# A change to a kernel

A Trainium2 kernel in raw Bass. Each change is traced through the code before it is run; then its result is given, and at the end why.

## The inputs

From the reference program:

~~~python
kernel_name = 'mk_perceiver_d1_seqx_r2_40a6de'
~~~

The reference program's inputs, by name, type and shape:

~~~text
x: float32 [4, 128, 512]
ctx_1024: float32 [4, 2048, 512]
L0_xattn_Wq: float32 [512, 512]
L0_xattn_bq: float32 [512]
L0_xattn_Wk: float32 [512, 512]
L0_xattn_bk: float32 [512]
L0_xattn_Wv: float32 [512, 512]
L0_xattn_bv: float32 [512]
L0_xattn_Wo: float32 [512, 512]
L0_xattn_bo: float32 [512]
L0_attn_Wq: float32 [512, 512]
L0_attn_Wk: float32 [512, 512]
L0_attn_Wv: float32 [512, 512]
L0_attn_Eq: float32 [129, 32]
L0_attn_Ek: float32 [129, 32]
L0_attn_Ev: float32 [129, 32]
L0_ffn_Wq: float32 [512, 512]
L0_ffn_bq: float32 [512]
L0_ffn_Wk: float32 [512, 512]
L0_ffn_bk: float32 [512]
L0_ffn_Wv: float32 [512, 512]
L0_ffn_bv: float32 [512]
L0_ffn_Wp: float32 [512, 512]
L0_ffn_bp: float32 [512]
L0_ffn_Wr: float32 [15, 512]
L0_ffn_br: float32 [15]
L0_ffn_Ws: float32 [2, 512]
L0_ffn_bs: float32 [2]
L0_ffn_temperature: float32 [16, 1, 1]
L0_ffn_query_embedding: float32 [16, 1, 32]
~~~

## The kernel

This version passes the check below. Parts that the changes do not touch are left out, as marked.

~~~python
from contextlib import ExitStack
import concourse.bass as bass
import numpy as np
from concourse import mybir
F32 = mybir.dt.float32
F32R = mybir.dt.float32r
ACT = mybir.ActivationFunctionType
ALU = mybir.AluOpType
AX = mybir.AxisListType
P = 128
B = 4
D = 512
C = D // P
H = 16
HD = D // H
J = P // HD
# ... lines 17 to 22 left out
LB = 16
LG = P // LB
WIN = P + LB - 1
ROWS = J * WIN
RUN = ROWS - LB + 1
PITCH = ROWS + LB + 4
GROUP = B * LB * PITCH - LB
SIDE = B * LB
# ... lines 31 to 33 left out
SCALE = float(HD) ** -0.5
def program(nc, a, out):
    with ExitStack() as ctx:
# ... lines 37 to 47 left out
        blocks = sb("blocks", [P, G, J, P])
# ... lines 49 to 66 left out
        ev_rel = extra[:, :].rearrange("p (l d) -> p l d", d=HD)
# ... lines 68 to 71 left out
        tab = sb("tab", [P, 3, 2 * P])
# ... lines 73 to 82 left out
        w_gate = sb("w_gate", [P, C, HD])
# ... lines 84 to 88 left out
        ps = ctx.enter_context(nc.psum_tensor("ps", [P, 8, 512], F32))
# ... lines 90 to 133 left out
        def ln_bank(k, b):
            return (b, LN_BANKS[b], (4, 5, 6, 0)[b])[k]
        def ln_source(k, b):
            return (x_res[:, b, :], ps[:, OUT_BANKS[b], :], ps[:, b, :])[k]
        wq_raw, wk_raw, wv_raw = (half(0, 16 * n, 16 * n + 16) for n in range(3))
        pos_w = tab[:, 2, :]
        k_lb = v_buf[:, 0].rearrange("p b n -> p (b n)").rearrange("p (h l b) -> p h l b", h=C, b=B)
        q_lb = k_t[:, :, :].rearrange("p h (l b) -> p h l b", b=B)
        def q_rows(hg):
            spare, at = (extra, B * ROWS) if hg < 2 else (flat, 6 * B * ROWS)
# ... lines 144 to 149 stand in the diff
        ring = blocks[:, :].rearrange("p g j q -> p (g j q)")
        flat = s_buf[:, :, :, :].rearrange("p n h q -> p (n h q)")
        def staged(n):
            base = (n + 2) % SLOTS * SLOT
            return ring[:, base:base + 2 * ROWS].rearrange("p (g j w) -> p g j w", g=2, j=J)
        def slot_landed(engine, *slots):
            for slot in slots:
                n = (slot - 2) % SLOTS
                engine.wait_ge(s[f"rel_out_{n}"], 32 * len(range(n, NROUND, SLOTS)))
        def rows_of(t):
# ... lines 160 to 162 left out
        def rq_part(u):
            slot = u % 3
            if slot == 2:
                return rows_of(extra[:, 0:B * ROWS])
            return rows_of(flat[:, (C + slot) * B * ROWS:(C + slot + 1) * B * ROWS])
        def heads(t):
            return t.rearrange("p b (j w) -> p b j w", j=J)[:, :, :, 0:P]
        lg_all = flat[:, 0:G * ROWS].rearrange("p (u b j w) -> p u b j w", u=C, b=B, j=J)[:, :, :, :, 0:P]
        def lg(u):
            return flat[:, u * B * ROWS:(u + 1) * B * ROWS].rearrange("p (n w) -> p n w", w=WIN)[:, :, 0:P]
        ev_rows = v_buf[:, 1]
        def per_head(t, b):
            return t[:, :].rearrange("p (c b j o) -> p b c j o", c=C, b=B, o=1)[:, b].broadcast_to([P, C, J, HD])
        def by_head(t):
            return t.rearrange("p (c j d) -> p c j d", c=C, j=J)
# ... lines 178 to 186 left out
        names = """x_in_0 x_in_1 x_in_2 x_in_3 wq_in wk_in wv_in cols_in bv_in bo_in tab_in ctx_in_0 ctx_in_1 ctx_hi ctx_lo wq_split xq_split wkv_hi wkv_lo wraw_in wodd_in wsplit_hi wsplit_lo wo_lo wq2_lo
# ... lines 188 to 192 left out
            zero_done wkb_ev_in kf_evac kr_evac qr_evac q2_psum q2_evac k2_psum v2_psum v2_evac rel_psum rq_evac rk_evac
# ... lines 194 to 204 left out
        WEIGHTS = [("Wo1", "kv_psum", k_step(T - 1, C - 1) + 1), ("Wk2", "kv_psum", 8 * T), ("Wq2", "wo_psum", B), ("Wv2", "k2_psum", C),
                   ("Wq3", "q2_psum", C), ("Wk3", "v2_psum", B), ("Wv3", "q3_psum", B), ("Wp3", "k3_psum", C)]
        @block.sync
        def _(sp):
            def load(dst, src, name):
                sp.dma_start(dst, src).then_inc(s[name], 16)
            first, rest = slice(0, C // 2), slice(C // 2, C)
# ... lines 212 to 219 left out
            load(tab[:, :, 0:2 * P - 1], a["RelTab"], "tab_in")
# ... lines 221 to 223 left out
            def ctx_load(t):
                if t >= 2:
                    sp.wait_ge(s["ctx_hi"], C * (t - 1))
                    sp.wait_ge(s["ctx_lo"], C * (t - 1))
# ... lines 228 to 235 left out
            def weight_load(n):
                if n < 2:
                    sp.wait_ge(s["ctx_hi"], C * (T - 1 + n))
                    sp.wait_ge(s["ctx_lo"], C * (T - 1 + n))
                elif n == 3:
                    sp.wait_ge(s["av_done"], C * T)
                    sp.wait_ge(s["wsplit_hi"], 2)
                else:
                    sp.wait_ge(s["wo_lo" if n == 2 else "wsplit_lo"], C if n == 2 else n - 1)
                if n == 4:
                    sp.wait_ge(s["wq2_lo"], 1)
# ... lines 247 to 253 stand in the diff
                    src = staged(n)[side * SIDE:(side + 1) * SIDE]
                    load(dst, src.rearrange("p g j w -> p g (j w)"), f"rel_out_{n % SLOTS}")
            def rel_load(kind, u):
                for n in (4 * u + 2 * kind, 4 * u + 2 * kind + 1):
                    sp.wait_ge(s[f"rel_out_{n % SLOTS}"], 32 * (n // SLOTS + 1))
                first = (u + kind * C) * LG * GROUP + LB - 1
                rows = bass.AP(scratch.tensor, first, [[B * PITCH - 1, P], [PITCH, B], [1, RUN]])
                if kind and u == C - 1:
                    sp.wait_ge(s["wsplit_lo"], 3)
                dst = rk_part(u) if kind else rq_part(u)
                load(dst[:, :, 0:RUN], rows, f"rk_in_{u}" if kind else f"rq_in_{u}")
# ... lines 265 to 268 left out
            for u in range(C):
                if u == 3:
                    sp.wait_ge(s["lg_psum"], 1)
# ... lines 272 to 280 left out
            sp.wait_ge(s["lg_psum"], 3)
            load(ev_rel, a["EvRel"], "wkb_ev_in")
            weight_load(5)
            sp.wait_ge(s["ev2"], 4)
            load(bias3, a["bias3"].rearrange("(o n) e -> o n e", o=1).broadcast_to([P, 3, D]), "ctxb_b3_in")
            weight_load(6)
            weight_load(7)
            for b in range(B):
                sp.wait_ge(s["fin_done"], b + 1)
                sp.dma_start(out[b], x_res[:, b, :]).then_inc(s["out_done"], 16)
            sp.wait_ge(s["out_done"], 16 * B)
        @block.tensor
        def _(pe):
            mm = nc.tensor.matmul
# ... lines 295 to 297 left out
                pe.wait_ge(s["ln_done"], B * k + b + 1)
                for c in range(C):
                    last = nc.tensor.transpose(ps[:, ln_bank(k, b), c * P:(c + 1) * P], y[:, b, c * P:(c + 1) * P], ident[:])
                last.then_inc(s["tr_done"], 1)
            def proj_t(slot, bank, done, hg, low_ready=None, x_parts=x_parts):
                for n, (u, v) in enumerate(PARTS):
                    if n == 2 and low_ready is not None:
                        pe.wait_ge(s[low_ready[0]], low_ready[1])
                    for c in range(C):
# ... lines 307 to 318 stand in the diff
                    if n == 2 and low_ready is not None:
                        pe.wait_ge(s[low_ready[0]], low_ready[1])
                    for c in range(C):
                        last = mm(ps[:, bank, :], x_parts[u][:, c, b * P:(b + 1) * P], w_parts[v][:, slot, c, :],
                                  start=n + c == 0, stop=n == 2 and c == C - 1)
                last.then_inc(done, 1)
            def residual_in(b):
                if b == 0:
                    pe.wait_ge(s["xb_done"], 1)
                    pe.wait_ge(s["kv_evac"], 8 * T)
                elif b == 1:
                    pe.wait_ge(s["attn_dve"], T + 2)
                mm(ps[:, OUT_BANKS[b], :], ident[:], x_res[:, b, :], start=True, stop=False, skip_group_check=True)
            def out_term(b, c, u, v, last):
                return mm(ps[:, OUT_BANKS[b], :], ctx_parts[1][u][:, c, b * P:(b + 1) * P], w_parts[v][:, 0, c, :],
                          start=False, stop=last, skip_group_check=True)
# ... lines 335 to 351 left out
            def out_proj(slot, bank, done, b, x_parts=x_parts, low_ready=None):
                for n, (u, v) in enumerate(PARTS):
                    if n == 2 and low_ready is not None:
                        pe.wait_ge(s[low_ready], b + 1)
                    for c in range(C):
                        last = mm(ps[:, bank, :], x_parts[u][:, b, c * P:(c + 1) * P], w_parts[v][:, slot, c, :],
                                  start=n + c == 0, stop=n == 2 and c == C - 1)
                last.then_inc(done, 1)
            def weight_ready(n):
                pe.wait_ge(s["wsplit_lo"], n)
            def project_k(t, i, products=slice(0, 3 * C)):
# ... lines 363 to 371 left out
                for n in range(3 * C)[products]:
# ... lines 373 to 375 left out
                    last = mm(ps[:, k_bank(t, i), :], w_parts[v][:, 0, n % C, i * P:(i + 1) * P],
                              ctx_parts[t % 2][u][:, n % C, :], start=n == 0, stop=n == 3 * C - 1, skip_group_check=True)
                if products.stop == 3 * C:
                    last.then_inc(s["kv_psum"], 1)
            def project_v(t, b, products=slice(0, 3 * C)):
# ... lines 381 to 386 left out
                elif (t, b) == (T - 1, 3):
                    pe.wait_ge(s["kv_evac"], v_step(t, 1) + 1)
                elif v_bank(t, b) == 4:
                    pe.wait_ge(s["kv_evac"], v_step(t, b))
                elif v_bank(t, b) == 6:
# ... lines 392 to 394 left out
                for n in range(3 * C)[products]:
                    u, v = PARTS[n // C]
                    last = mm(ps[:, v_bank(t, b), :], ctx_parts[t % 2][u][:, n % C, b * P:(b + 1) * P],
                              w_parts[v][:, 1, n % C, :], start=n == 0, stop=n == 3 * C - 1, skip_group_check=True)
                if products.stop == 3 * C:
                    last.then_inc(s["kv_psum"], 1)
            def score(t, w):
# ... lines 402 to 411 left out
                for b in range(B):
                    for j in range(J):
                        rows, keys = slice(j * HD, (j + 1) * HD), slice(b * P, (b + 1) * P)
                        pair = ps[:, j, :].rearrange("p (i q v) -> p i q v", i=2, v=2)[:, b // 2, :, b % 2]
                        last = mm(pair, k_t[rows, w, keys], q_t[rows, w, keys], start=True, stop=True, skip_group_check=True)
                last.then_inc(s["s_psum"], 1)
            def attend(t, w):
# ... lines 419 to 424 left out
                elif w < 3:
# ... lines 426 to 431 left out
                bank = av_bank(t, w)
                probs = piece(t, 2 * w, 2).rearrange("p e (u i q v) -> p (e u) i q v", u=2, i=2, v=2)
                for b in range(B):
                    for j in range(J):
                        h = w * J + j
                        last = mm(ps[j * HD:(j + 1) * HD, bank, b * P:(b + 1) * P], v_of(t)[:, b, h * HD:(h + 1) * HD],
                                  probs[:, j, b // 2, :, b % 2], start=b == 0 and (opens or t == 0),
                                  stop=opens or t == T - 1, skip_group_check=True)
# ... lines 440 to 442 left out
            def head_sums(n):
                for p in range(n):
                    pe.wait_ge(s["exp_done"], 8 * (T - 1) + p + 1)
                    for u in range(2):
                        last = mm(ps[:, 1, :], ident[:], piece(T - 1, p)[:, 0, u * D:(u + 1) * D], start=p + u == 0,
                                  stop=p == n - 1 and u == 1, skip_group_check=True)
                last.then_inc(s["s_psum"], 1)
            def keep_warm(bank, n):
                for _ in range(n):
                    mm(ps[:, bank, 0:P], ident[:], ident[:], start=True, stop=True, skip_group_check=True)
            def first_keys(k, n):
# ... lines 454 to 457 left out
                elif v:
# ... lines 459 to 461 left out
                for hg in range(C):
                    for c in (2 * k, 2 * k + 1):
                        last = mm(ps[:, k_bank(0, hg), :], w_parts[v][:, 0, c, hg * P:(hg + 1) * P], x_parts[u][:, c, :],
                                  start=(k, n, c) == (0, 0, 0), stop=(k, n, c) == (1, 2, C - 1), skip_group_check=True)
                    if (k, n) == (1, 2):
                        last.then_inc(s["kv_psum"], 1)
            def query(hg, n):
# ... lines 469 to 477 left out
                elif v:
# ... lines 479 to 481 left out
                for c in range(C):
                    last = mm(ps[:, q_bank(hg), :], (wq_hi, wq_lo)[v][:, c, hg * P:(hg + 1) * P], (xq_hi, xq_lo)[u][:, c, :],
                              start=n == 0 and c == 0, stop=n == 1 and c == C - 1, skip_group_check=True)
# ... lines 485 to 502 left out
            mm(ps[:, 0, 0:2 * P - 1], r_all[0:HD, :], pos_w[0:HD, 0:2 * P - 1], start=True,
               stop=True).then_inc(s["pos_psum"], 1)
            query(0, 1)
            def gather(w):
# ... lines 507 to 509 left out
                mm(ps[:, av_bank(T - 2, w), :], ident[:], acc[:, w // 2, :], start=True, stop=False, skip_group_check=True)
# ... lines 511 to 515 left out
            project_v(0, 0, slice(0, AHEAD))
            score(0, C - 1)
            project_v(0, 0, slice(AHEAD, 3 * C))
# ... lines 519 to 522 left out
            for t in range(2, T):
                last_tile = t == T - 1
                project_k(t, 0, slice(0 if t == 2 else AHEAD, 3 * C))
# ... lines 526 to 531 left out
                project_k(t, 2, slice(0, AHEAD))
                score(t, 1)
                project_k(t, 2, slice(AHEAD, 3 * C))
# ... lines 535 to 543 left out
                else:
                    project_k(t + 1, 0, slice(0, AHEAD))
# ... lines 546 to 575 left out
            def first_keys2():
                weight_ready(1)
                pe.wait_ge(s["x1_done"], 1)
                for part in range(2):
                    pe.wait_ge(s["x_hi_done"], 2 * C + 2 * part + 2)
                    cols_b = slice(2 * part * P, 2 * part * P + 2 * P)
                    for v in range(2):
                        for c in range(C):
                            mm(ps[:, 4, cols_b], w_parts[v][:, 1, c, 0:P], x_hi[:, c, cols_b],
                               start=part + v + c == 0, stop=False, skip_group_check=True)
                pe.wait_ge(s["x_lo_done"], 2 * C)
                for c in range(C):
# ... lines 588 to 618 stand in the diff
                            r = 4 * part + 2 * g + side
# ... lines 620 to 633 stand in the diff
            def logits(u):
                pe.wait_ge(s[f"rq_in_{u}"], 16)
                if u == 0:
                    pe.wait_ge(s["kr_evac"], C)
                else:
                    pe.wait_ge(s["lg_done"], u)
                for j in (0, 2, 3, 1):
                    if u == 0 and j == 1:
                        pe.wait_ge(s["qr_evac"], C)
                    for b in range(B):
                        mm(ps[:, 4 + j, b * P:(b + 1) * P], heads(rq_part(u))[:, b, j, :], ident[:],
                           start=b == 0, stop=False, is_transpose=True, skip_group_check=True)
                for b in range(B):
                    for j in range(J):
                        rows = slice(j * HD, (j + 1) * HD)
                        last = mm(ps[:, 4 + j, b * P:(b + 1) * P], q_rows(u)[rows, b * P:(b + 1) * P],
                                  k_rows(u)[rows, b * P:(b + 1) * P], start=False, stop=True, skip_group_check=True)
                last.then_inc(s["lg_psum"], 1)
            def attention_t(u, batches=range(B)):
# ... lines 653 to 657 left out
                elif u == 2:
                    pe.wait_ge(s["v2_evac"], 3)
                elif u == C - 1:
                    pe.wait_ge(s["lg_done"], C + 1)
                for b in batches:
                    if u in (1, 2):
                        pe.wait_ge(s["at_done"], B * (u - 1) + b + 1)
                        if (u, b) == (1, 1):
                            pe.wait_ge(s["v2_evac"], 2)
                    if u == C - 1:
                        pe.wait_ge(s["exp2"], C + b)
                    for j in range(J):
# ... lines 670 to 682 stand in the diff
            logits(0)
            for n in range(14, 16):
                relative(n)
            logits(1)
            values2(0, 0)
            attention_t(0)
            logits(2)
            values2(1, 1)
            attention_t(1)
# ... lines 692 to 695 left out
            def attend2(hg):
                for b in range(B):
                    if hg == C - 1:
                        pe.wait_ge(s["at_done"], 3 * B + b + 1)
                    for j in range(J):
                        part = slice((hg * J + j) * HD, (hg * J + j + 1) * HD)
                        last = mm(ps[j * HD:(j + 1) * HD, b, hg * P:(hg + 1) * P], v_buf[:, 1, b, part],
                                  probs_t(hg)[:, b, j, :], start=hg == 0, stop=hg == C - 1, skip_group_check=True)
# ... lines 704 to 713 left out
            def attended_t(b):
                pe.wait_ge(s["av2_evac"], b + 1)
                for hg in range(C):
                    last = mm(ps[:, b, hg * P:(hg + 1) * P], k_t[:, b, hg * P:(hg + 1) * P], ident[:],
                              start=hg == 0, stop=False, is_transpose=True, skip_group_check=True)
                last.then_inc(s["av2_t"], 1)
            pe.wait_ge(s["wkb_ev_in"], 32)
            for bank in range(4):
                if bank == 1:
                    for b in range(B):
                        attended_t(b)
                for n in range(8):
                    for i in range(4):
                        l = i * HD + bank * 8 + n
                        last = mm(ps[i * HD:(i + 1) * HD, 4 + bank, n * 64:(n + 1) * 64], ev_rel[:, l, :],
                                  blocks[:, :, :, l].rearrange("p (u b) j -> p b u j", u=C), start=n == 0, stop=n == 7,
                                  skip_group_check=True)
                last.then_inc(s["ev2"], 1)
            def queries3(b):
                if b == 0:
                    weight_ready(4)
                for n, (u, v) in enumerate(PARTS):
# ... lines 736 to 743 left out
                    for c in range(C):
                        last = mm(ps[:, THIRD_BANKS[b], :], x_parts[u][:, c, b * P:(b + 1) * P], w_parts[v][:, 0, c, :],
                                  start=n + c == 0, stop=n == 2 and c == C - 1, skip_group_check=True)
                last.then_inc(s["q3_psum"], 1)
            def table_values(b):
                pe.wait_ge(s["av2_done"], b + 1)
                pe.wait_ge(s["ev_mul"], b + 1)
                mm(ps[:, b, :], ident[:], ev_rows[:, b, :], start=False, stop=True,
                   skip_group_check=True).then_inc(s["x2_psum"], 1)
            def add_zeros(n):
                for _ in range(n):
                    mm(ps[:, B - 1, 0:P], m_all[:], ident[:], start=False, stop=False, skip_group_check=True)
# ... lines 756 to 784 left out
            def logits3(u):
# ... lines 786 to 791 left out
                for b in range(B):
                    for j in range(J):
                        rows = slice(j * HD, (j + 1) * HD)
                        cols_b = slice(b * P, (b + 1) * P)
                        last = mm(ps[:, j, cols_b], q3_t[rows, u, cols_b], k_t[rows, u, cols_b], start=True, stop=True,
                                  skip_group_check=True)
                last.then_inc(s["lg3_psum"], 1)
            def attention3_t(u, batches=range(B)):
                pe.wait_ge(s["exp3"], u + 1)
                for b in batches:
# ... lines 802 to 805 left out
                    for j in range(J):
                        last = nc.tensor.transpose(ps[:, THIRD_BANKS[b], j * P:(j + 1) * P], lg3(u)[:, b * J + j, :], ident[:])
                    last.then_inc(s["at3_psum"], 1)
            def values3_sum(u):
# ... lines 810 to 813 left out
                for b in range(B):
                    for j in range(J):
                        h = u * J + j
                        last = mm(ps[j * HD:(j + 1) * HD, b, u * P:(u + 1) * P], v_buf[:, 1, b, h * HD:(h + 1) * HD],
                                  probs_t(u)[:, b, j, :], start=u == 0, stop=u == C - 1, skip_group_check=True)
                    if u == C - 1:
                        last.then_inc(s["av3"], 1)
            def gates():
                pe.wait_ge(s["ot3_done"], B)
                for hg in range(C):
                    for b in range(B):
                        last = mm(ps[b * HD:(b + 1) * HD, THIRD_BANKS[0], 0:P], w_gate[:, hg, :],
                                  k_t[:, b, hg * P:(hg + 1) * P], start=hg == 0, stop=hg == C - 1, skip_group_check=True)
# ... lines 827 to 871 left out
        def _(act):
            copy = nc.scalar.copy
# ... lines 874 to 876 left out
            def weight_hi(n):
                if n == 1:
                    act.wait_ge(s["wodd_in"], 16)
                elif n == 3:
# ... lines 881 to 884 left out
                copy(w_hi[:, n % 2], weight_raw(n)).then_inc(s["wsplit_hi"], 1)
            def ctx_split(t, b):
# ... lines 887 to 890 left out
                rows = slice(b * P, (b + 1) * P)
                copy(ctx_parts[t % 2][0][:, :, rows], raw_of(t)[:, :, rows]).then_inc(s["ctx_hi"], 1)
# ... lines 893 to 898 left out
            def v_copy(t, b):
# ... lines 900 to 902 left out
                elif t >= 2:
                    act.wait_ge(s["av_done"], C * (t - 1))
                copy(v_of(t)[:, b, :], ps[:, v_bank(t, b), :]).then_inc(s["kv_evac"], 1)
            def s_copy(t, w):
# ... lines 907 to 909 left out
                for u in range(2):
                    copy(piece(t, 2 * w + u).rearrange("p e (u n) -> p (e u) n", u=2),
                         ps[:, 2 * u:2 * u + 2, :]).then_inc(s["s_evac"], 1)
            def late_copy(t, w):
# ... lines 914 to 916 left out
                copy((late if t > 0 else acc)[:, w // 2, :], ps[:, av_bank(t, w), :]).then_inc(s["late_evac"], 1)
# ... lines 918 to 926 left out
            def first_weight_hi(k, name):
                part = slice(2 * k, 2 * k + 2)
                act.wait_ge(s[name], 16)
                copy(w_hi[:, 0, part], wk_raw[:, part]).then_inc(s["wkv_hi"], 1)
            def first_ctx_hi(k, name):
                act.wait_ge(s[name], 16)
                for c in (2 * k, 2 * k + 1):
                    copy(x_hi[:, c, :], raw[:, c, :]).then_inc(s["ctx_hi"], 1)
            def query_hi(b):
                act.wait_ge(s["tr_done"], b + 1)
                copy(xq_hi[:, :, b * P:(b + 1) * P],
# ... lines 938 to 953 left out
            copy(wq_hi[:, 0:2], wq_raw[:, 0:2]).then_inc(s["wq_split"], 1)
# ... lines 955 to 1022 left out
            def split_hi(k, b):
# ... lines 1024 to 1026 left out
                copy(x_hi[:, :, b * P:(b + 1) * P],
# ... lines 1028 to 1033 left out
            for c in range(C):
                act.wait_ge(s["av_done"], C * (T - 1) + c + 1)
                copy(odd_hi[:, c, :], ps[:, av_bank(T - 1, c), :]).then_inc(s["x_hi_done"], 1)
            def residual1(b):
                act.wait_ge(s["ln_done"], B + b + 1)
                copy(x_res[:, b, :], ps[:, OUT_BANKS[b], :]).then_inc(s["x1_done"], 1)
            for b in range(B - 1):
                ln_std(1, b)
                residual1(b)
            ln_std(1, B - 1)
            for b in range(B):
                split_hi(1, b)
# ... lines 1046 to 1060 stand in the diff
            def exp2(u):
                if u < C - 1:
                    act.wait_ge(s["sub2"], u + 1)
                    nc.scalar.activation(lg(u), lg(u), ACT.Exp, scale=SCALE).then_inc(s["exp2"], 1)
                    return
                for b in range(B):
                    if b % 2 == 0:
                        act.wait_ge(s["sub2"], C + b // 2)
                    for n in range(b * J, b * J + J):
                        last = nc.scalar.activation(lg(u)[:, n, :], lg(u)[:, n, :], ACT.Exp, scale=SCALE,
                                                    bias=rmax[:, u * H + n:u * H + n + 1])
                    last.then_inc(s["exp2"], 1)
            def at_copy(u):
                base = 0 if u < C - 1 else 4
                slot_landed(act, *((0, 1), (2, 3), (4,), (5,))[u])
                for b in range(B):
                    act.wait_ge(s["at_psum"], B * u + b + 1)
                    copy(probs_t(u)[:, b], ps[:, base + b, :].rearrange("p (j l) -> p j l", j=J)).then_inc(s["at_done"], 1)
            keys2(0)
# ... lines 1080 to 1087 stand in the diff
            relative(15)
            exp2(0)
            values2(0, 0)
            at_copy(0)
            exp2(1)
            values2(1, 1)
            at_copy(1)
            values2(2, 0)
            exp2(2)
            at_copy(2)
# ... lines 1098 to 1100 left out
            for b in range(B):
                act.wait_ge(s["av2"], b + 1)
                copy(k_t[:, b, :], ps[:, b, :]).then_inc(s["av2_evac"], 1)
            weight_hi(5)
            def residual2(b):
                act.wait_ge(s["ln_done"], 2 * B + b + 1)
                copy(x_res[:, b, :], ps[:, b, :]).then_inc(s["x2_done"], 1)
# ... lines 1108 to 1133 left out
            def at3_copy(u):
                for b in range(B):
                    act.wait_ge(s["at3_psum"], B * u + b + 1)
                    copy(probs_t(u)[:, b], ps[:, THIRD_BANKS[b], :].rearrange("p (j q) -> p j q", j=J)).then_inc(s["at3_done"], 1)
# ... lines 1138 to 1158 left out
            for b in range(B):
                act.wait_ge(s["av3"], b + 1)
                copy(k_t[:, b, :], ps[:, b, :]).then_inc(s["ot3_evac"], 1)
            for b in range(B):
                act.wait_ge(s["ot3_done"], b + 1)
                copy(x_hi[:, b, :], k_t[:, b, :]).then_inc(s["ot3_hi"], 1)
# ... lines 1165 to 1167 left out
        def _(pool):
# ... lines 1169 to 1181 left out
            def v_bias(t, b):
                pool.wait_ge(s["kv_evac"], v_step(t, b) + 1)
                v = v_of(t)[:, b, :]
                pool.tensor_tensor(v, v, bv_all, ALU.add).then_inc(s["v_ready"], 1)
            def ctx_split(t, b):
                pool.wait_ge(s["ctx_hi"], B * t + b + 1)
                rows = slice(b * P, (b + 1) * P)
                hi, lo = ctx_parts[t % 2]
                pool.tensor_tensor(lo[:, :, rows], raw_of(t)[:, :, rows], hi[:, :, rows],
# ... lines 1191 to 1194 left out
            def out_weight_lo(c):
                pool.wait_ge(s["wsplit_hi"], 1)
                done = pool.tensor_tensor(w_lo[:, 0, c], raw[:, c], w_hi[:, 0, c], ALU.subtract)
                done.then_inc(s["wo_lo"], 1)
            def spread(t, n):
                return t[:, :].rearrange("p (o q u) -> p o q u", o=1, u=1).broadcast_to([P, n, P, 2])
            def pairs(t, p, n):
                return piece(t, p, n).rearrange("p e (u q v) -> p (e u) q v", q=P, v=2)
            def subtract(t):
                pool.wait_ge(s["m_done"], 2 * t + 1)
                part = pairs(t, 6, 2)
                pool.tensor_tensor(part, part, spread(m_all, 8), ALU.subtract).then_inc(s["sub_pool"], 1)
            def normalise(t, first=8 - POOL_PIECES, end=8):
                pool.wait_ge(s["r_done"], 2 * t + 1)
                for p in range(first, end):
                    part = pairs(t, p, 1)
                    pool.tensor_tensor(part, part, spread(r_all, 4), ALU.mult).then_inc(s["attn_pool"], 1)
            def late_add(t, w):
# ... lines 1213 to 1216 left out
                pool.tensor_tensor(acc[:, n, :], acc[:, n, :], late[:, n, :], ALU.add).then_inc(s["acc_done"], 1)
# ... lines 1218 to 1221 left out
            bo = bo_all.rearrange("p (o e) -> p o e", o=1).broadcast_to([P, B, D])
            pool.tensor_tensor(x_res[:], x_res[:], bo, ALU.add).then_inc(s["xb_done"], 1)
            for t in range(T):
                if 1 <= t < T - 1:
                    normalise(t - 1)
                elif t == T - 1:
# ... lines 1228 to 1267 left out
            bp = bias3[:, 2:3, :].broadcast_to([P, B, D])
            pool.tensor_tensor(x_res[:], x_res[:], bp, ALU.add).then_inc(s["xp_done"], 1)
# ... lines 1270 to 1273 left out
        def _(dve):
# ... lines 1275 to 1286 left out
            def split_lo(k, b):
                dve.wait_ge(s["x_hi_done"], B * (k + 1) + b + 1)
                cols_b = slice(b * P, (b + 1) * P)
# ... lines 1290 to 1295 left out
            def first_weight_lo(k):
                part = slice(2 * k, 2 * k + 2)
                dve.wait_ge(s["wkv_hi"], k + 1)
                tt(w_lo[:, 0, part], wk_raw[:, part], w_hi[:, 0, part], ALU.subtract).then_inc(s["wkv_lo"], 1)
# ... lines 1300 to 1315 left out
            for b in range(B):
                dve.wait_ge(s["x_hi_done"], b + 1)
                cols_b = slice(b * P, (b + 1) * P)
# ... lines 1319 to 1322 left out
            tt(pos_w[0:HD, 0:2 * P - 1], tab[0:HD, 1, 0:2 * P - 1], tab[0:HD, 2, 0:2 * P - 1],
# ... lines 1324 to 1329 left out
            nc.vector.tensor_copy(pos_w[0:SIDE, 0:2 * P - 1], ps[0:SIDE, 0, 0:2 * P - 1]).then_inc(s["pos_done"], 1)
            nc.vector.tensor_copy(pos_w[SIDE:P, LB:2 * P - 1], ps[SIDE:P, 0, 0:2 * P - 1 - LB]).then_inc(s["pos_done"], 1)
# ... lines 1332 to 1340 left out
            def pairs(t, p, n):
# ... lines 1342 to 1362 left out
            def subtract(t):
                dve.wait_ge(s["m_done"], 2 * t + 2)
                for u in range(3):
                    part = pairs(t, 2 * u, 2)
                    tt(part, part, m_wide.broadcast_to([P, 8, P, 2]), ALU.subtract).then_inc(s["sub_dve"], 1)
            def total(t, k):
# ... lines 1369 to 1372 left out
                nc.vector.tensor_reduce(r_ps if k == 0 else z_next[:, k % 2, :], over_pairs(t, p, n), AX.XY,
                                        ALU.add).then_inc(s["sum_done"], 1)
            def inverse(t):
                dve.wait_ge(s["sum_done"], 3 * t + 2)
                tt(r_ps, r_ps, z_next[:, 1, :], ALU.add).then_inc(s["z_steps"], 1)
# ... lines 1378 to 1380 left out
                tt(r_ps, r_ps, z_next[:, 0, :], ALU.add).then_inc(s["z_steps"], 1)
# ... lines 1382 to 1387 left out
            def inverse_last():
                t = T - 1
                dve.wait_ge(s["sum_done"], 3 * t + 2)
                tt(r_ps, r_ps, z_next[:, 1, :], ALU.add).then_inc(s["z_steps"], 1)
                total(t, 2)
                dve.wait_ge(s["s_psum"], C * T + 1)
                nc.vector.tensor_reduce(m_next[:, 0, :], ps[:, 1, :].rearrange("p (u q v) -> p q u v", u=2, v=2), AX.XY,
                                        ALU.add).then_inc(s["sum_done"], 1)
                dve.wait_ge(s["sum_done"], 3 * t + 3)
                dve.wait_ge(s["z_steps"], 2 * t + 1)
                tt(r_ps, r_ps, z_next[:, 0, :], ALU.add).then_inc(s["z_steps"], 1)
                dve.wait_ge(s["sum_done"], 3 * t + 4)
                dve.wait_ge(s["z_steps"], 2 * t + 2)
                tt(r_ps, r_ps, m_next[:, 0, :], ALU.add).then_inc(s["z_steps"], 1)
# ... lines 1402 to 1406 left out
            def normalise(t):
                dve.wait_ge(s["r_done"], 2 * t + 2)
                for p, n in ((0, 2),) if t < T - 1 else ((0, 2), (2, 2), (4, 2)):
                    part = pairs(t, p, n)
                    tt(part, part, r_wide.broadcast_to([P, 4 * n, P, 2]), ALU.mult).then_inc(s["attn_dve"], 1)
# ... lines 1412 to 1442 left out
            for b in range(B):
                moments1(b)
                normalised(1, b)
            for b in range(B):
                split_lo(1, b)
            dve.wait_ge(s["wsplit_hi"], 3)
            tt(w_lo[:, 0, 2:4], raw[:, 2:4], w_hi[:, 0, 2:4], ALU.subtract).then_inc(s["wq2_lo"], 1)
            dve.wait_ge(s["soft_act"], 2)
            nc.vector.scalar_tensor_tensor(soft[:, 0], temp[:], 0.0, soft[:, 2], ALU.max, ALU.add).then_inc(s["soft_dve"], 1)
            dve.wait_ge(s["soft_dve"], 2)
            tt(cols[:, 3, :], cols[:, 3, :], soft[:, 0, H:H + C], ALU.mult).then_inc(s["qe_done"], 1)
            def relative(n):
# ... lines 1455 to 1465 stand in the diff
                dve.wait_ge(s["lg_psum"], u + 1)
                dve.wait_ge(s[f"rk_in_{u}"], 16)
                part = heads(rk_part(u))
                tt(part, ps[:, 4:8, :].rearrange("p j (b m) -> p b j m", b=B), part, ALU.add).then_inc(s["lg_done"], 1)
            def softmax2(u):
                dve.wait_ge(s["lg_done"], u + 1)
                nc.vector.tensor_reduce(rmax[:, u * H:(u + 1) * H], lg(u), AX.X, ALU.max).then_inc(s["max2"], 1)
                dve.wait_ge(s["max2"], u + 1)
                tt(lg(u), lg(u), keys(rmax, u), ALU.subtract).then_inc(s["sub2"], 1)
            def softmax2_last(n):
                u = C - 1
                part = heads(rk_part(u))[:, 2 * n:2 * n + 2]
                tt(part, ps[:, 4:8, :].rearrange("p j (b m) -> p b j m", b=B)[:, 2 * n:2 * n + 2], part,
                   ALU.add).then_inc(s["lg_done"], 1)
                dve.wait_ge(s["lg_done"], C + n)
                top = rmax[:, u * H + 8 * n:u * H + 8 * n + 8]
                nc.vector.tensor_reduce(top, lg(u)[:, 8 * n:8 * n + 8], AX.X, ALU.max).then_inc(s["max2"], 1)
                dve.wait_ge(s["max2"], C + n)
                nc.vector.tensor_scalar(top, top, -SCALE, None, ALU.mult).then_inc(s["sub2"], 1)
            def total2(u):
# ... lines 1486 to 1499 stand in the diff
                if hg < C - 1:
                    query_rows(hg)
# ... lines 1502 to 1508 stand in the diff
            softmax2_last(1)
            dve.wait_ge(s["v2_psum"], B)
            nc.vector.tensor_copy(v_buf[:, 1, B - 1, :], ps[:, 1, :]).then_inc(s["v2_dve"], 1)
            for u in range(1, C):
                total2(u)
            dve.wait_ge(s["sum2"], C)
            nc.vector.reciprocal(rinv[:], rsum[:]).then_inc(s["rinv2"], 1)
            dve.wait_ge(s["rinv2"], 1)
            dve.wait_ge(s["x1_done"], B)
            for b in range(B):
# ... lines 1519 to 1521 left out
                tt(ps[:, b, :], ps[:, b, :], x_res[:, b, :], ALU.add).then_inc(s["av2_done"], 1)
            def ev_transpose(b):
                if b == 0:
                    dve.wait_ge(s["ev2"], 4)
                cols_ev = ps[:, 4:8, :].rearrange("p a n -> p (a n)").rearrange("p (l n) -> p n l", l=HD)
                nc.vector.transpose(ev_rows[:, b, :].rearrange("p (n d) -> p n d", d=HD),
# ... lines 1528 to 1544 left out
            def bias_q3(b):
                dve.wait_ge(s["q3_psum"], b + 1)
                tt(q3[:, b, :], ps[:, THIRD_BANKS[b], :], bias3[:, 0, :], ALU.add).then_inc(s["q3_bias"], 1)
            def squares3(b):
                dve.wait_ge(s["q3_sq"], b + 1)
                nc.vector.tensor_reduce(rsum[:, b * H:(b + 1) * H], sq3[:, b, :].rearrange("p (h d) -> p h d", d=HD), AX.X,
                                        ALU.add).then_inc(s["q3_ss"], 1)
            def bias_v3(b):
                dve.wait_ge(s["v3_psum"], b + 1)
                tt(v_buf[:, 1, b, :], ps[:, THIRD_BANKS[b], :], bias3[:, 1, :], ALU.add).then_inc(s["v3_done"], 1)
            def softmax3(u):
                dve.wait_ge(s["lg3_psum"], u + 1)
                part = ps[:, 0:J, :].rearrange("p j (b m) -> p b j m", b=B)
                top = rmax[:, u * H:(u + 1) * H]
                nc.vector.tensor_reduce(top.rearrange("p (b j) -> p b j", b=B), part, AX.X, ALU.max).then_inc(s["max3"], 1)
                dve.wait_ge(s["max3"], u + 1)
                wide = top.rearrange("p (b j o) -> p b j o", b=B, o=1).broadcast_to([P, B, J, P])
                tt(lg3(u).rearrange("p (b j) m -> p b j m", b=B), part, wide, ALU.subtract).then_inc(s["sub3"], 1)
            def total3(u):
                dve.wait_ge(s["exp3"], u + 1)
                nc.vector.tensor_reduce(rsum[:, u * H:(u + 1) * H], lg3(u), AX.X, ALU.add).then_inc(s["sum3"], 1)
# ... lines 1566 to 1584 left out
            tt(r3.rearrange("p (b h) -> p b h", b=B), rinv[:, :].rearrange("p (b h) -> p b h", b=B),
               soft[:, 0:1, 0:H].broadcast_to([P, B, H]), ALU.mult).then_inc(s["q3_rsp"], 1)
            dve.wait_ge(s["q3_rsp"], 2)
            for b in range(B):
                dst = q3[:, b, :].rearrange("p (h d) -> p h d", d=HD)
                tt(dst, dst, r3[:, b * H:(b + 1) * H].rearrange("p (h o) -> p h o", o=1).broadcast_to([P, H, HD]),
                   ALU.mult).then_inc(s["q3_done"], 1)
            dve.wait_ge(s["qe_done"], 1)
            for hg in (2, 3):
                dve.wait_ge(s["q3t_psum"], hg + 1)
                nc.vector.tensor_scalar(q3_t[:, hg, :], ps[:, hg, :], cols[:, 3, hg:hg + 1], None,
                                        ALU.add).then_inc(s["q3t_dve"], 1)
# ... lines 1597 to 1623 left out
            tt(gate[:], ps[:, THIRD_BANKS[1], 0:P].rearrange("p (b g) -> p b g", b=B)[:, :, 0:NG],
               b_gate[:, :].rearrange("p (o g) -> p o g", o=1).broadcast_to([P, B, NG]), ALU.add).then_inc(s["g_bias"], 1)
# ... lines 1626 to 1630 left out
            tt(routed, routed, gtmp[:, :, 0:1].broadcast_to([P, B, NR]), ALU.subtract).then_inc(s["g_sub"], 1)
            tt(shared, shared, gtmp[:, :, 1:2].broadcast_to([P, B, 2]), ALU.subtract).then_inc(s["g_sub"], 1)
# ... lines 1633 to 1635 left out
            nc.vector.tensor_reduce(gtmp[:, :, 2], routed, AX.X, ALU.add).then_inc(s["g_steps"], 1)
            nc.vector.tensor_reduce(gtmp[:, :, 3], shared, AX.X, ALU.add).then_inc(s["g_steps"], 1)
            dve.wait_ge(s["g_top"], B)
            nc.vector.tensor_reduce(gtmp[:, :, 4], top8[:, :, 0:3], AX.X, ALU.add).then_inc(s["g_steps"], 1)
# ... lines 1640 to 1642 left out
            tt(shared, shared, gtmp[:, :, 3:4].broadcast_to([P, B, 2]), ALU.mult).then_inc(s["g_steps"], 1)
# ... lines 1644 to 1646 left out
            tt(gtmp[:, :, 5], gate[:, :, NR], gate[:, :, NR + 1], ALU.add).then_inc(s["g_steps"], 1)
# ... lines 1648 to 1653 left out
            tt(rstd[:], gtmp[:, :, 6], gtmp[:, :, 7], ALU.add).then_inc(s["g_steps"], 1)
            dve.wait_ge(s["g_steps"], 10)
            dve.wait_ge(s["xp_done"], 1)
            for b in range(B):
                dve.wait_ge(s["y_psum"], b + 1)
                nc.vector.scalar_tensor_tensor(x_res[:, b, :], ps[:, b, :], rstd[:, b:b + 1], x_res[:, b, :],
                                               ALU.mult, ALU.add).then_inc(s["fin_done"], 1)
def kernel(**inputs):
# ... lines 1662 to 1668 left out
    arrays = {
# ... lines 1670 to 1677 left out
        "RelTab": np.tile(np.stack([f["L0_attn_Ek"][np.clip(127 - span, -64, 64) + 64].T,
                                    f["L0_attn_Eq"][np.clip(span - 127, -64, 64) + 64].T,
                                    f["L0_attn_Ek"][np.clip(span - 127, -64, 64) + 64].T], axis=1), (J, 1, 1)),
        "Wq3": chunks(f["L0_ffn_Wq"].T), "Wk3": chunks(f["L0_ffn_Wk"].T), "Wv3": chunks(f["L0_ffn_Wv"].T),
        "Wp3": chunks(f["L0_ffn_Wp"].T),
        "Wg": chunks(np.concatenate([f["L0_ffn_Wr"], f["L0_ffn_Ws"], np.zeros((HD - NG, D), np.float32)]).T),
        "bg": np.concatenate([f["L0_ffn_br"], f["L0_ffn_bs"]]),
        "temp": f["L0_ffn_temperature"].reshape(H),
        "temp_rows": np.repeat(f["L0_ffn_temperature"].reshape(C, J), HD, axis=1).T,
# ... lines 1687 to 1690 left out
    aps = {k: nc.dram_tensor("in_" + k, v.shape, mybir.dt.from_np(v.dtype), kind="ExternalInput").ap()
           for k, v in arrays.items()}
    out = nc.dram_tensor("out", (B, P, D), F32, kind="ExternalOutput").ap()
# ... lines 1694 to 1696 left out
~~~

## The check

Each version is built for the chip and then run in the instruction-level simulator with its race detector on. The run must end, and the outputs must be finite and agree with the reference within bounds. A version can fail by a data race, a semaphore race, a deadlock, NaN or inf, wrong values, a read of memory that it has not written, or a refusal by the build. The simulator fills memory that was never written with NaN and refuses most reads of bytes that still belong to an earlier tile.

## Change 1, to the kernel above

~~~diff
--- before.py
+++ after.py
@@ -144,6 +144,8 @@
             return spare[:, at + hg % 2 * D:at + hg % 2 * D + D]
         def k_rows(hg):
             return v_buf[:, 1, hg, :]
+        def rel_bank(n, pair):
+            return ((0, 2), (6, 0), (2, 6))[n][pair] if n < 3 else 2 * pair
         def by_row(t):
             return t.rearrange("p l b -> p b l")
         scratch = nc.dram_tensor("rel_scratch", (2, C, LG * GROUP), F32, kind="Internal").ap()
@@ -247,7 +249,7 @@
                 load(weight_raw(n), a[WEIGHTS[n][0]], "wodd_in" if n in (1, 3) else "wraw_in")
             def rel_store(n):
                 kind = n // 2 % 2
-                sp.wait_ge(s["rk_evac" if kind else "rq_evac"], n // 4 * 2 + n % 2 + 1)
+                sp.wait_ge(s["rk_evac" if kind else "rq_evac"], 2 * (n // 4 * 2 + n % 2 + 1))
                 first = (n // 4 + kind * C) * LG * GROUP + 4 * (n % 2) * GROUP
                 for side in range(2):
                     dst = bass.AP(scratch.tensor, first + side * GROUP, [[PITCH, SIDE], [2 * GROUP, 2], [1, ROWS]])
@@ -307,12 +309,12 @@
                         last = mm(ps[:, bank, :], w_parts[v][:, slot, c, hg * P:(hg + 1) * P], x_parts[u][:, c, :],
                                   start=n + c == 0, stop=n == 2 and c == C - 1)
                 last.then_inc(done, 1)
-            def proj_half(slot, bank, done, hg, k):
+            def proj_part(slot, bank, done, hg, k, of):
                 terms = [(u, v, c) for u, v in PARTS for c in range(C)]
-                for u, v, c in terms[6 * k:6 * k + 6]:
+                for u, v, c in terms[len(terms) * k // of:len(terms) * (k + 1) // of]:
                     last = mm(ps[:, bank, :], w_parts[v][:, slot, c, hg * P:(hg + 1) * P], x_parts[u][:, c, :],
                               start=(u, v, c) == terms[0], stop=(u, v, c) == terms[-1], skip_group_check=True)
-                if k == 1:
+                if k == of - 1:
                     last.then_inc(done, 1)
             def proj_n(slot, bank, done, b, x_parts=x_parts, low_ready=None):
                 for n, (u, v) in enumerate(PARTS):
@@ -588,31 +590,37 @@
                     last = mm(ps[:, 4, :], w_hi[:, 1, c, 0:P], x_lo[:, c, :], start=False, stop=c == C - 1,
                               skip_group_check=True)
                 last.then_inc(s["k2_psum"], 1)
-            def keys2(hg, k):
+            def keys2(hg, k, of=2):
                 if k == 0:
-                    pe.wait_ge(s["kf_evac"], hg)
+                    pe.wait_ge(s["kf_evac"], 2 * hg)
                     pe.wait_ge(s["kr_evac"], hg)
-                proj_half(1, 4, s["k2_psum"], hg, k)
-            def queries2(hg, k):
+                proj_part(1, 4, s["k2_psum"], hg, k, of)
+            def queries2(hg, k, of=2):
                 if k == 0 and hg > 0:
-                    pe.wait_ge(s["q2_evac"], hg)
+                    pe.wait_ge(s["q2_evac"], 2 * hg)
                     pe.wait_ge(s["qr_evac"], hg)
                 if k == 0 and hg == 0:
                     weight_ready(2)
                     pe.wait_ge(s["wq2_lo"], 1)
                     pe.wait_ge(s["x1_done"], 2)
-                proj_half(0, 5, s["q2_psum"], hg, k)
+                proj_part(0, 5, s["q2_psum"], hg, k, of)
             def relative(n):
                 hg, kind, part = n // 4, n // 2 % 2, n % 2
                 rows_lb, table = (q_lb, 0) if kind else (k_lb, 1)
                 if n == 0:
                     pe.wait_ge(s["x1_done"], B)
+                elif n == 1:
+                    pe.wait_ge(s["rq_evac"], 1)
+                elif n == 2:
+                    pe.wait_ge(s["rq_evac"], 3)
+                elif n == 3:
+                    pe.wait_ge(s["rq_evac"], 4)
+                    pe.wait_ge(s["rk_evac"], 1)
                 elif n % 4 in (1, 2):
-                    pe.wait_ge(s["rq_evac"], 2 * hg + n % 4)
+                    pe.wait_ge(s["rq_evac"], 2 * (2 * hg + n % 4))
                 else:
-                    pe.wait_ge(s["rk_evac"], 2 * ((n - 1) // 4) + (1 if n % 4 == 3 else 2))
-                if part == 0:
-                    pe.wait_ge(s["q2_evac" if kind else "kf_evac"], hg + 1)
+                    pe.wait_ge(s["rk_evac"], 2 * (2 * ((n - 1) // 4) + (1 if n % 4 == 3 else 2)))
+                pe.wait_ge(s["q2_evac" if kind else "kf_evac"], 2 * hg + part + 1)
                 for g in range(2):
                     for side in range(2):
                         for j in range(J):
@@ -620,14 +628,14 @@
                             rows = slice(j * HD, (j + 1) * HD)
                             group = rows_lb[rows, hg, r * LB:(r + 1) * LB, :].rearrange("p l b -> p (l b)")
                             window = P - LB * (r + 1)
-                            last = mm(ps[side * SIDE:(side + 1) * SIDE, j, g * WIN:(g + 1) * WIN], group,
-                                      tab[rows, table, window:window + WIN], start=True, stop=True, skip_group_check=True)
+                            last = mm(ps[side * SIDE:(side + 1) * SIDE, rel_bank(n, j // 2) + j % 2, g * WIN:(g + 1) * WIN],
+                                      group, tab[rows, table, window:window + WIN], start=True, stop=True, skip_group_check=True)
                 last.then_inc(s["rel_psum"], 1)
             def values2(b, bank):
                 if b == 0:
                     weight_ready(3)
                 if b == 0:
-                    pe.wait_ge(s["rk_evac"], 2 * C)
+                    pe.wait_ge(s["rk_evac"], 4 * C)
                 else:
                     pe.wait_ge(s["at_done"], (2, B + 1, 2 * B + 2)[b - 1])
                 proj_n(1, bank, s["v2_psum"], b)
@@ -670,13 +678,22 @@
                         last = nc.tensor.transpose(ps[:, base + b, j * P:(j + 1) * P], lg_all[:, u, b, j, :], ident[:])
                     last.then_inc(s["at_psum"], 1)
             first_keys2()
+            queries2(0, 0, 4)
             for k in range(2):
-                queries2(0, k)
                 relative(k)
+                queries2(0, k + 1, 4)
+            queries2(0, 3, 4)
             for hg in range(1, C):
-                for k in range(2):
-                    keys2(hg, k)
-                    relative(4 * hg - 2 + k)
+                if hg == 1:
+                    for k in range(2):
+                        keys2(1, k, 4)
+                        relative(2 + k)
+                    for k in range(2, 4):
+                        keys2(1, k, 4)
+                else:
+                    for k in range(2):
+                        keys2(hg, k)
+                        relative(4 * hg - 2 + k)
                 for k in range(2):
                     queries2(hg, k)
                     relative(4 * hg + k)
@@ -1046,15 +1063,25 @@
             residual1(B - 1)
             def keys2(hg):
                 act.wait_ge(s["k2_psum"], hg + 1)
-                copy(by_row(k_lb[:, hg]), ps[:, 4, :].rearrange("p (b l) -> p b l", b=B)).then_inc(s["kf_evac"], 1)
+                for rows in (slice(0, SIDE), slice(SIDE, P)):
+                    copy(by_row(k_lb[:, hg, rows]),
+                         ps[:, 4, :].rearrange("p (b l) -> p b l", b=B)[:, :, rows]).then_inc(s["kf_evac"], 1)
             def queries2(hg):
                 act.wait_ge(s["q2_psum"], hg + 1)
-                copy(by_row(q_lb[:, hg]), ps[:, 5, :].rearrange("p (b l) -> p b l", b=B)).then_inc(s["q2_evac"], 1)
+                for rows in (slice(0, SIDE), slice(SIDE, P)):
+                    copy(by_row(q_lb[:, hg, rows]),
+                         ps[:, 5, :].rearrange("p (b l) -> p b l", b=B)[:, :, rows]).then_inc(s["q2_evac"], 1)
             def relative(n):
                 act.wait_ge(s["rel_psum"], n + 1)
                 if n >= SLOTS:
                     act.wait_ge(s[f"rel_out_{n % SLOTS}"], 32 * (n // SLOTS))
-                copy(staged(n), ps[:, 0:J, 0:2 * WIN].rearrange("p j (g w) -> p g j w", g=2)).then_inc(s["rk_evac"], 1)
+                if n >= 4:
+                    copy(staged(n), ps[:, 0:J, 0:2 * WIN].rearrange("p j (g w) -> p g j w", g=2)).then_inc(s["rk_evac"], 2)
+                    return
+                for pair in range(2):
+                    bank = rel_bank(n, pair)
+                    copy(staged(n)[:, :, 2 * pair:2 * pair + 2],
+                         ps[:, bank:bank + 2, 0:2 * WIN].rearrange("p j (g w) -> p g j w", g=2)).then_inc(s["rk_evac"], 1)
             def values2(b, bank):
                 act.wait_ge(s["v2_psum"], b + 1)
                 copy(v_buf[:, 1, b, :], ps[:, bank, :]).then_inc(s["v2_evac"], 1)
@@ -1080,8 +1107,11 @@
             queries2(0)
             for hg in range(1, C):
                 relative(4 * hg - 2)
-                keys2(hg)
+                if hg > 1:
+                    keys2(hg)
                 relative(4 * hg - 1)
+                if hg == 1:
+                    keys2(hg)
                 queries2(hg)
             weight_hi(3)
             relative(14)
@@ -1455,11 +1485,14 @@
                 dve.wait_ge(s["rel_psum"], n + 1)
                 if n >= SLOTS:
                     dve.wait_ge(s[f"rel_out_{n % SLOTS}"], 32 * (n // SLOTS))
-                for g in range(2):
-                    window = P - LB * (n % 2 * 4 + 2 * g + 1)
-                    p_w = pos_w[:, window:window + WIN].rearrange("p (o w) -> p o w", o=1).broadcast_to([P, J, WIN])
-                    done = tt(staged(n)[:, g], ps[:, 0:J, g * WIN:(g + 1) * WIN], p_w, ALU.add)
-                done.then_inc(s["rq_evac"], 1)
+                pairs = [(pair, 2) for pair in (0, 2)] if n < 4 else [(0, J)]
+                for j, width in pairs:
+                    bank = rel_bank(n, j // 2)
+                    for g in range(2):
+                        window = P - LB * (n % 2 * 4 + 2 * g + 1)
+                        p_w = pos_w[:, window:window + WIN].rearrange("p (o w) -> p o w", o=1).broadcast_to([P, width, WIN])
+                        done = tt(staged(n)[:, g, j:j + width], ps[:, bank:bank + width, g * WIN:(g + 1) * WIN], p_w, ALU.add)
+                    done.then_inc(s["rq_evac"], width // 2)
             def keys(t, b):
                 return t[:, b * H:(b + 1) * H].rearrange("p (h o) -> p h o", o=1).broadcast_to([P, H, P])
             def add2(u):
@@ -1486,14 +1519,17 @@
                 dve.wait_ge(s["exp2"], u + 1 if u < C - 1 else C - 1 + B)
                 nc.vector.tensor_reduce(rsum[:, u * H:(u + 1) * H], lg(u), AX.X, ALU.add).then_inc(s["sum2"], 1)
             def query_rows(hg):
-                dve.wait_ge(s["q2_evac"], hg + 1)
+                dve.wait_ge(s["q2_evac"], 2 * hg + 2)
                 nc.vector.tensor_copy(q_rows(hg), ps[:, 5, :]).then_inc(s["qr_evac"], 1)
             def key_rows(hg):
-                dve.wait_ge(s["kf_evac"], hg + 1)
+                dve.wait_ge(s["kf_evac"], 2 * hg + 2)
                 nc.vector.tensor_copy(k_rows(hg), ps[:, 4, :]).then_inc(s["kr_evac"], 1)
             for hg in range(C):
-                key_rows(hg)
+                if hg > 0:
+                    key_rows(hg)
                 relative(4 * hg)
+                if hg == 0:
+                    key_rows(hg)
                 if hg == C - 1:
                     query_rows(hg)
                 relative(4 * hg + 1)
@@ -1502,7 +1538,8 @@
             for u in range(C - 1):
                 add2(u)
                 softmax2(u)
-            total2(0)
+                if u == 1:
+                    total2(0)
             dve.wait_ge(s["lg_psum"], C)
             dve.wait_ge(s["rk_in_3"], 16)
             softmax2_last(0)
~~~

### Trace

1. The diff, in order.
- `rel_bank(n, pair)`: PSUM banks for the relative products, (0,2), (6,0), (2,6) for n = 0, 1, 2 and (0,2) for the rest.
- `rel_store`: the wait count on `rq_evac`/`rk_evac` is doubled.
- `proj_half` becomes `proj_part` with `of` pieces. It writes bank 4 or 5.
- PE `keys2`, `queries2`, `relative`, `values2`: new counts on `kf_evac`, `q2_evac`, `rq_evac`, `rk_evac`; the matmul output goes through `rel_bank`.
- PE main order: hg 0 queries and hg 1 keys are cut into quarters around relative(0..3).
- ACT `keys2`/`queries2`: two copies per bank. ACT `relative`: two copies for n < 4, otherwise one copy with an increment of 2.
- ACT order: `keys2(1)` goes after `relative(3)`.
- DVE `relative`: by bank pairs for n < 4. `query_rows`/`key_rows`: counts doubled. `key_rows(0)` goes after `relative(0)`. `total2(0)` goes after `softmax2(1)`.

2. Banks. With j//2 as pair and j%2 added, n=0 writes banks 0,1,2,3 for j=0..3; n=1 writes 6,7,0,1; n=2 writes 2,3,6,7; n=3 and later write 0..3. DVE reads `bank:bank + width` with `bank = rel_bank(n, j // 2)` for j = 0, 2, so it gets the same banks. ACT does likewise with `rel_bank(n, pair)`. For n >= 4 the width is J = 4 from bank 0. Each j keeps its own bank within one n, so row tiles do not share a bank. The top bank is 7, and 2*WIN = 286 columns fit in 512.

3. Does a rewritten bank still have a reader? `rq_evac` after DVE: n=0 gives 1 (banks 0,1), then 2 (banks 2,3); n=1 gives 3 (banks 6,7), then 4 (banks 0,1). PE n=1 writes 6,7,0,1 and waits `rq_evac` 1: banks 0,1 are free, and DVE may still read 2,3, which are other banks. PE n=2 writes 2,3,6,7 and waits 3, which covers n=0 entirely and banks 6,7 of n=1; DVE then reads only 0,1. PE n=3 writes 0..3 and waits `rq_evac` 4 and `rk_evac` 1 (banks 2,3 of n=2); ACT may still read 6,7. The Trainium skill's PSUM page makes bank × quadrant the unit of collision; every overlap here is on different banks.

4. Later trips. n=4: `rk_evac` 2*(0+2) = 4, which is n=2 and n=3 in two increments each. n=5: `rq_evac` 2*(2+1) = 6, n=4 having added `width // 2` = 2. n=6: 8. n=7: `rk_evac` 2*(2*1+1) = 6. n=8: 8. n=13: `rq_evac` 14. n=14: 16. n=15: `rk_evac` 2*(6+1) = 14. The total of each is 16 = 4*C, as `values2(0)` asks.

5. First use of banks 6,7 at n=1: does an earlier stage still read them? `relative(0)` has waited `x1_done` B, so the residual copies from OUT_BANKS are complete, and each followed its `ln_done`. `first_keys2` waits `x_hi_done` up to 2C+4 and `x_lo_done` 2C before reading all of x_lo, so the layer-norm banks have been read. The constants for those banks and part of the split code are left out; the printed waits cover these stages. After n=2, ACT's read of 6,7 is complete before PE passes n=4's `rk_evac` 4, long before `logits(0)` writes banks 4..7.

6. Operand halves. `group` for part 0 uses r = 0..3, so l = 0..63; part 1 uses 64..127. ACT copies `slice(0, SIDE)` (64) first. The wait `2 * hg + part + 1` gives 1, then 2 for hg 0, and 7, 8 for hg 3. In k_lb the layout is (l b), so the halves are disjoint contiguous 256-element runs; PE reading the first while ACT writes the second does not overlap. Shapes: [P,64,4] by rows to [P,4,64], against ps "p b l" cut to [P,4,64]: equal.

7. Banks 4 and 5. `keys2(1,0,4)` waits `kf_evac` 2 and `kr_evac` 1: both halves copied and `key_rows(0)` complete. `key_rows(hg)` waits 2*hg+2, so DVE does not read bank 4 beside ACT. `queries2(1,0)` waits `q2_evac` 2 and `qr_evac` 1. `proj_part` with of=4 takes terms 0:3, 3:6, 6:9, 9:12; with of=2, six each. Start falls on terms[0], stop and increment on the last. The interleaved matmuls start only in other banks, so the accumulation bits of bank 4 or 5 survive.

8. DMA staging. `rel_store` n=0 waits 2, n=1 waits 4, n=2 waits `rk_evac` 2, n=4 waits 2*3 = 6, n=15 waits 16. Each is the count after the last pair of that round, so no half-filled slot is sent. DVE's g=0 write precedes g=1, whose completion increments; the engine queue is strict FIFO by the Trainium skill. The slot reuse wait on `rel_out` is still ahead of the copies.

9. Increments of 2 on ACT and DVE (`then_inc(s["rk_evac"], 2)`, `width // 2` = 2). The skill's quick reference lists compute semaphores as incremented by 1. Would the build refuse 2? The same call takes a value argument and is used with 16 for DMA; all waits are greater-or-equal on even values at those points, so the arithmetic is sound. The code printed shows no other compute increment above 1, so this stays a residual risk rather than a shown fault.

10. Deadlock, hg 0. PE: first_keys2 (k2_psum 1), a query quarter, relative(0) needing `kf_evac` 1. ACT `keys2(0)` gives 2. DVE relative(0), then key_rows(0), then relative(1). PE relative(1) needs `rq_evac` 1 and `kf_evac` 2: available. PE ends the quarters, q2_psum 1; ACT `queries2(0)` gives `q2_evac` 2; DVE query_rows(0) gives `qr_evac` 1.

11. hg 1. PE keys2(1,0) has kr_evac 1; relative(2) needs rq 3, q2_evac 1; ACT relative(2) gives rk 1, 2; PE relative(3) follows; ACT relative(3) gives 4. PE's last quarters give k2_psum 2, and only then does ACT `keys2(1)` wait for it, so the swapped order matches. PE relative(4) needs kf_evac 3: ACT supplies 4. DVE key_rows(1) needs 4, then relative(4). PE keys2(2,0) needs kf_evac 4, kr_evac 2: available. hg 2 and 3 alternate as ACT's relative, keys2, relative, queries2. For hg 3 query_rows(3) waits q2_evac 8 after relative(12), while PE runs queries2(3,1) without needing DVE beyond it. No cycle.

12. `total2(0)` after `softmax2(1)`: it waits exp2 >= 1; ACT `exp2(0)` needs sub2 1, given by softmax2(0), and stands after relative(15), whose PE work needs no later DVE step. It writes rsum columns of u=0 and remains the first `sum2` increment. PE logits(2) waits lg_done 2, already given by add2(1). No cycle.

13. Remaining doubt: a left-out line might wait on one of the rescaled semaphores; no printed line with an old count remains. The riskiest new access is n=2 writing banks 2,3,6,7 while DVE still drains n=1; `pe.wait_ge(s["rq_evac"], 3)` closes it. The forecast is a pass, with the increment of 2 as the main uncertainty.

Verdict before the run: it passes the check (chance of passing: 84 in 100).

### Result

The version passed the check.

## Why change 1 passed

A near version failed with a data race:

~~~text
PsumBankConflict: PSUM bank conflict (core 0): DVE READ(ps) and the earlier PE WRITE(ps) both use PSUM bank 0, partitions 0-31, and nothing orders them: the earlier instruction is PE instruction #3779 and engine DVE is only synchronized with PE instructions through #3778.
Prior Instruction I-4626 :  PE Matmult wait:S[kf_evac]>=1 out=[dt.float32@ps_set+143:[[4096, 64], [1, 143]]] in=[dt.float32@tab_set+336:[[768, 32], [1, 143]], dt.float32@v_buf_set+128:[[4096, 32], [1, 64]]] start_tensor_calc=True stop_tensor_calc=True tile_size=(32, 64) tile_position=(0, 0) 
[cut]
~~~

From that version to this one (the hunks that bear on the fault; 2 others are left out):

~~~diff
--- before.py
+++ after.py
@@ -145,4 +145,6 @@
         def k_rows(hg):
             return v_buf[:, 1, hg, :]
+        def rel_bank(n, pair):
+            return ((0, 2), (6, 0), (2, 6))[n][pair] if n < 3 else 2 * pair
         def by_row(t):
             return t.rearrange("p l b -> p b l")
@@ -603,25 +605,31 @@
                     pe.wait_ge(s["x1_done"], 2)
                 proj_part(0, 5, s["q2_psum"], hg, k, of)
-            def relative_half(n, g):
+            def relative(n):
                 hg, kind, part = n // 4, n // 2 % 2, n % 2
                 rows_lb, table = (q_lb, 0) if kind else (k_lb, 1)
                 if n == 0:
                     pe.wait_ge(s["x1_done"], B)
+                elif n == 1:
+                    pe.wait_ge(s["rq_evac"], 1)
+                elif n == 2:
+                    pe.wait_ge(s["rq_evac"], 3)
+                elif n == 3:
+                    pe.wait_ge(s["rq_evac"], 4)
+                    pe.wait_ge(s["rk_evac"], 1)
+                elif n % 4 in (1, 2):
+                    pe.wait_ge(s["rq_evac"], 2 * (2 * hg + n % 4))
                 else:
-                    before = (n - 1) // 4 * 2 + (n - 1) % 2
-                    pe.wait_ge(s["rk_evac" if (n - 1) // 2 % 2 else "rq_evac"], 2 * before + g + 1)
+                    pe.wait_ge(s["rk_evac"], 2 * (2 * ((n - 1) // 4) + (1 if n % 4 == 3 else 2)))
                 pe.wait_ge(s["q2_evac" if kind else "kf_evac"], 2 * hg + part + 1)
-                for side in range(2):
-                    for j in range(J):
-                        r = 4 * part + 2 * g + side
-                        rows = slice(j * HD, (j + 1) * HD)
-                        group = rows_lb[rows, hg, r * LB:(r + 1) * LB, :].rearrange("p l b -> p (l b)")
-                        window = P - LB * (r + 1)
-                        last = mm(ps[side * SIDE:(side + 1) * SIDE, j, g * WIN:(g + 1) * WIN], group,
-                                  tab[rows, table, window:window + WIN], start=True, stop=True, skip_group_check=True)
+                for g in range(2):
+                    for side in range(2):
+                        for j in range(J):
+                            r = 4 * part + 2 * g + side
+                            rows = slice(j * HD, (j + 1) * HD)
+                            group = rows_lb[rows, hg, r * LB:(r + 1) * LB, :].rearrange("p l b -> p (l b)")
+                            window = P - LB * (r + 1)
+                            last = mm(ps[side * SIDE:(side + 1) * SIDE, rel_bank(n, j // 2) + j % 2, g * WIN:(g + 1) * WIN],
+                                      group, tab[rows, table, window:window + WIN], start=True, stop=True, skip_group_check=True)
                 last.then_inc(s["rel_psum"], 1)
-            def relative(n):
-                for g in range(2):
-                    relative_half(n, g)
             def values2(b, bank):
                 if b == 0:
@@ -1066,9 +1073,14 @@
                          ps[:, 5, :].rearrange("p (b l) -> p b l", b=B)[:, :, rows]).then_inc(s["q2_evac"], 1)
             def relative(n):
+                act.wait_ge(s["rel_psum"], n + 1)
                 if n >= SLOTS:
                     act.wait_ge(s[f"rel_out_{n % SLOTS}"], 32 * (n // SLOTS))
-                for g in range(2):
-                    act.wait_ge(s["rel_psum"], 2 * n + g + 1)
-                    copy(staged(n)[:, g], ps[:, 0:J, g * WIN:(g + 1) * WIN]).then_inc(s["rk_evac"], 1)
+                if n >= 4:
+                    copy(staged(n), ps[:, 0:J, 0:2 * WIN].rearrange("p j (g w) -> p g j w", g=2)).then_inc(s["rk_evac"], 2)
+                    return
+                for pair in range(2):
+                    bank = rel_bank(n, pair)
+                    copy(staged(n)[:, :, 2 * pair:2 * pair + 2],
+                         ps[:, bank:bank + 2, 0:2 * WIN].rearrange("p j (g w) -> p g j w", g=2)).then_inc(s["rk_evac"], 1)
             def values2(b, bank):
                 act.wait_ge(s["v2_psum"], b + 1)
@@ -1471,11 +1483,15 @@
             tt(cols[:, 3, :], cols[:, 3, :], soft[:, 0, H:H + C], ALU.mult).then_inc(s["qe_done"], 1)
             def relative(n):
+                dve.wait_ge(s["rel_psum"], n + 1)
                 if n >= SLOTS:
                     dve.wait_ge(s[f"rel_out_{n % SLOTS}"], 32 * (n // SLOTS))
-                for g in range(2):
-                    dve.wait_ge(s["rel_psum"], 2 * n + g + 1)
-                    window = P - LB * (n % 2 * 4 + 2 * g + 1)
-                    p_w = pos_w[:, window:window + WIN].rearrange("p (o w) -> p o w", o=1).broadcast_to([P, J, WIN])
-                    tt(staged(n)[:, g], ps[:, 0:J, g * WIN:(g + 1) * WIN], p_w, ALU.add).then_inc(s["rq_evac"], 1)
+                pairs = [(pair, 2) for pair in (0, 2)] if n < 4 else [(0, J)]
+                for j, width in pairs:
+                    bank = rel_bank(n, j // 2)
+                    for g in range(2):
+                        window = P - LB * (n % 2 * 4 + 2 * g + 1)
+                        p_w = pos_w[:, window:window + WIN].rearrange("p (o w) -> p o w", o=1).broadcast_to([P, width, WIN])
+                        done = tt(staged(n)[:, g, j:j + width], ps[:, bank:bank + width, g * WIN:(g + 1) * WIN], p_w, ALU.add)
+                    done.then_inc(s["rq_evac"], width // 2)
             def keys(t, b):
                 return t[:, b * H:(b + 1) * H].rearrange("p (h o) -> p h o", o=1).broadcast_to([P, H, P])
~~~

The easiest place to break is a DVE or ACT read of a PSUM bank that PE is refilling. The PSUM skill page sets the rule: TensorE writes and another engine's accesses must be kept apart by bank × quadrant, not by address; the message checks the same.

The near version split each round by columns. Its `relative_half` put both g halves in bank j, and DVE waited `2 * n + g + 1`. The PE write at `ps_set+143` is the g=1 half of round 0: WIN is 143, and `tab_set+336` is 256 + 80, the window of r=2. DVE, synchronized only through #3778, read bank 0, likely the g=0 columns: disjoint columns, same bank.

Here PE runs both g loops and increments `rel_psum` once per round, and the readers wait `n + 1`, so no bank is read while its own round is being written. Those two lines also stand in the starting kernel. The overlap now gained is between rounds, by whole banks: round 1 writes 6,7,0,1 after `rq_evac` 1, while DVE may still read 2,3; round 2 waits for 3; round 3 waits for `rq_evac` 4 and `rk_evac` 1, while ACT may still read 6,7.

The trace in hindsight. The forecast was right. Step 3 decided it, by matching each rewritten bank to the evacuation count that frees it. The counts in steps 4, 8, 10 and 11 recompute as stated. Step 3 covers only reuse between rounds; the order inside a round, which the near version broke, rests on `last.then_inc(s["rel_psum"], 1)` with the `n + 1` wait, and the trace never quotes that pair. Step 5 rested partly on left-out bank constants and split code. Step 8 took the completion of g=1, with queue order, as enough for the DVE g=0 write. The result settles, for the check, the increment of 2 doubted in step 9 and the left-out waits doubted in step 13; no chip run was made.

To carry over. When a change lets a reader start on part of a PSUM result while TensorE produces the rest, check that the parts lie in different banks (or quadrants), since disjoint columns of one bank still conflict.
